# A change to a kernel

A Trainium2 kernel in Tile for eight cores. Each change is traced through the code before it is run; then its result is given, and at the end why.

## The reference

~~~python
import numpy as np
import jax
import jax.numpy as jnp
def _softmax(x, axis=-1):
    return jax.nn.softmax(x, axis=axis)
def _gelu(x):
    return jax.nn.gelu(x, approximate=True)
def _silu(x):
    return jax.nn.silu(x)
def _sigmoid(x):
    return jax.nn.sigmoid(x)
def _layernorm(x, axis=-1, eps=1e-05):
    m = jnp.mean(x, axis=axis, keepdims=True)
    v = jnp.var(x, axis=axis, keepdims=True)
    return (x - m) / jnp.sqrt(v + eps)
def _scatter_add(tgt, idx, src, axis=0):
    return tgt.at[idx].add(src)
def _segment_sum(src, seg, n):
    return jax.ops.segment_sum(src, seg, n)
kernel_name = 'mk_adaln_ffn_d1_seqx_r4_7113fd'
def setup_float32(seed: int=0):
    np.random.seed(seed)
    _w = jnp.asarray
    def _rec_inputs():
        import jax
        import jax.numpy as jnp
        _rk = jax.random.key(0)
        x = -0.000125 + 0.9999 * jax.random.normal(jax.random.fold_in(_rk, 1), (128, 64, 256), jnp.float32)
        _lenS = 64 - jax.random.randint(jax.random.fold_in(_rk, 7), (128,), 0, max(1, 64 // 4) + 1, jnp.int32)
        _lenS2 = 64 - jax.random.randint(jax.random.fold_in(_rk, 8), (128,), 0, max(1, 64 // 4) + 1, jnp.int32)
        cond_1024 = -0.00493535 + 1.00056 * jax.random.normal(jax.random.fold_in(_rk, 11), (128, 256), jnp.float32)
        return (x, cond_1024)
    x, cond_1024 = _rec_inputs()
    def _L0_cond_setup():
        import jax, jax.numpy as jnp
        import numpy as np
        import math
        N, T, D, H = (64, 128, 256, 256)
        key = jax.random.key(0)
        k1, k2, k3, k4 = jax.random.split(key, 4)
        x = jax.random.normal(k1, (N, T, D), dtype=jnp.float32)
        h0 = jax.random.normal(k2, (N, H), dtype=jnp.float32)
        Wx = jax.random.normal(k3, (D, H), dtype=jnp.float32) / math.sqrt(D)
        Wh = jax.random.normal(k4, (H, H), dtype=jnp.float32) / math.sqrt(H)
        b = jnp.zeros((H,), dtype=jnp.float32)
        return {'x': x, 'h0': h0, 'Wx': Wx, 'Wh': Wh, 'b': b}
    _L0_cond_all = _L0_cond_setup()
    _L0_cond_in = {k: v for k, v in _L0_cond_all.items() if k in ('Wx', 'Wh', 'b')}
    del _L0_cond_all
    def _L0_ffn_setup():
        import jax, jax.numpy as jnp
        import numpy as np
        B, S, D, E = (2, 512, 256, 8)
        key = jax.random.key(0)
        ks = jax.random.split(key, 5)
        x = jax.random.normal(ks[0], (B, S, D), dtype=jnp.float32)
        router_w = jax.random.normal(ks[1], (E, D), dtype=jnp.float32) * 0.02
        router_b = jnp.zeros((E,), dtype=jnp.float32)
        expert_w = jax.random.normal(ks[2], (E, D, D), dtype=jnp.float32) * 0.02
        expert_b = jnp.zeros((E, D), dtype=jnp.float32)
        return {'x': x, 'router_w': router_w, 'router_b': router_b, 'expert_w': expert_w, 'expert_b': expert_b}
    _L0_ffn_all = _L0_ffn_setup()
    _L0_ffn_in = {k: v for k, v in _L0_ffn_all.items() if k in ('router_w', 'router_b', 'expert_w', 'expert_b')}
    del _L0_ffn_all
    return {'x': x, 'cond_1024': cond_1024, 'L0_cond_Wx': _L0_cond_in['Wx'], 'L0_cond_Wh': _L0_cond_in['Wh'], 'L0_cond_b': _L0_cond_in['b'], 'L0_ffn_router_w': _L0_ffn_in['router_w'], 'L0_ffn_router_b': _L0_ffn_in['router_b'], 'L0_ffn_expert_w': _L0_ffn_in['expert_w'], 'L0_ffn_expert_b': _L0_ffn_in['expert_b']}
def reference_float32(x, cond_1024, L0_cond_Wx, L0_cond_Wh, L0_cond_b, L0_ffn_router_w, L0_ffn_router_b, L0_ffn_expert_w, L0_ffn_expert_b):
    import jax
    import jax.numpy as jnp
    def _L0_cond_ref(x, h0, Wx, Wh, b):
        import jax, jax.numpy as jnp
        import numpy as np
        import math
        N, T, D, H = (64, 128, 256, 256)
        xW = jnp.einsum('ntd,dh->nth', x, Wx) + b
        def step(prev_h, xw_t):
            next_h = jnp.tanh(prev_h @ Wh + xw_t)
            return (next_h, next_h)
        _, hs = jax.lax.scan(step, h0, jnp.swapaxes(xW, 0, 1))
        return jnp.swapaxes(hs, 0, 1)
    def _L0_ffn_ref(x, router_w, router_b, expert_w, expert_b):
        import jax, jax.numpy as jnp
        import numpy as np
        B, S, D, E = (2, 512, 256, 8)
        logits = jnp.einsum('bsd,ed->bse', x, router_w) + router_b
        probs = jax.nn.softmax(logits, axis=-1)
        weights = jnp.max(probs, axis=-1)
        top1 = jnp.argmax(probs, axis=-1)
        y_all = jnp.einsum('bsd,eod->bseo', x, expert_w) + expert_b
        y = jnp.take_along_axis(y_all, top1[:, :, None, None], axis=2)[:, :, 0, :]
        out = y * weights[:, :, None]
        return out
    x = x + _L0_ffn_ref(_L0_cond_ref(x, cond_1024, L0_cond_Wx, L0_cond_Wh, L0_cond_b), L0_ffn_router_w, L0_ffn_router_b, L0_ffn_expert_w, L0_ffn_expert_b)
    return x
_drawn_inputs = setup_float32
def setup_float32(seed=0):
    import zlib
    import numpy as np
    out = dict(_drawn_inputs(seed))
    spreads = {'L0_cond_b': (0.0, 0.426),
     'L0_ffn_router_b': (0.0, 0.286),
     'L0_ffn_expert_b': (0.0, 0.457)}
    factors = {'cond_1024': 7.126}
    for name, (base, spread) in spreads.items():
        noise = np.random.default_rng([zlib.crc32(name.encode()), seed]).standard_normal(out[name].shape)
        drawn = base * np.exp(spread * noise) if base else spread * noise
        out[name] = jnp.asarray(drawn.astype(out[name].dtype))
    for name, factor in factors.items():
        out[name] = (out[name] * factor).astype(out[name].dtype)
    return out
def setup_inputs():
    return {k: jnp.asarray(v).astype(jnp.bfloat16) for k, v in setup_float32(0).items()}
def reference(**inputs):
    out = reference_float32(**{k: v.astype(jnp.float32) for k, v in inputs.items()})
    return jax.tree.map(lambda v: v.astype(jnp.bfloat16), out)
~~~

## The kernel

This version passes the check below.

~~~python
from contextlib import ExitStack
import concourse.bass as bass
import concourse.tile as tile
from concourse import mybir
from concourse.libnrt import get_dma_mask_from_physical, logical_to_physical_core_id, PhysicalAddress
from concourse.masks import make_identity
BF = mybir.dt.bfloat16
F32 = mybir.dt.float32
U32 = mybir.dt.uint32
AF = mybir.ActivationFunctionType
ALU = mybir.AluOpType
ET = mybir.EngineType
N, T, D, E = 16, 64, 256, 8
TB = 8
HS = 3
NB = T // TB
def input_shard_spec():
    ax = ("core_a", "core_b", "hbm")
    return {"x": (ax, None, None), "cond_1024": (ax, None)}
def kernel(tc, ins, outs):
    nc = tc.nc
    x, h0 = ins["x"], ins["cond_1024"]
    Wx, Wh, bvec = ins["L0_cond_Wx"], ins["L0_cond_Wh"], ins["L0_cond_b"]
    rw, rb = ins["L0_ffn_router_w"], ins["L0_ffn_router_b"]
    ew, eb = ins["L0_ffn_expert_w"], ins["L0_ffn_expert_b"]
    out = outs[0]
    with ExitStack() as st:
        cpool = st.enter_context(tc.sbuf_pool(name="const", bufs=1))
        wpool = st.enter_context(tc.sbuf_pool(name="work", bufs=2))
        mpool = st.enter_context(tc.sbuf_pool(name="mask", bufs=4))
        pacc = st.enter_context(tc.psum_pool(name="pacc", bufs=2))
        pmo = st.enter_context(tc.psum_pool(name="pmo", bufs=2))
        pmk = st.enter_context(tc.psum_pool(name="pmk", bufs=1))
        pms = st.enter_context(tc.psum_pool(name="pms", bufs=1))
        xs = cpool.tile([128, NB, D], BF, name="xs")
        xv = x.rearrange("n (b t) d -> b t n d", t=TB)
        wh = cpool.tile([128, 2, 256], BF, name="wh")
        wx = cpool.tile([128, 2, 256], BF, name="wx")
        h0s = cpool.tile([128, D], BF, name="h0s")
        brow = cpool.tile([128, 256], BF, name="brow")
        rrow = cpool.tile([128, E], BF, name="rrow")
        ebp = cpool.tile([128, D], BF, name="ebp")
        rws = cpool.tile([128, D], BF, name="rws")
        ews = [cpool.tile([128, 2, D], BF, name=f"ews{e}") for e in range(E)]
        ones = cpool.tile([128, 128], BF, name="ones")
        ident = cpool.tile([128, 128], BF, name="ident")
        zer = cpool.tile([128, 512], BF, name="zer")
        iota = cpool.tile([128, E], F32, name="iota")
        iotap = cpool.tile([128, 1], F32, name="iotap")
        iota8 = cpool.tile([128, E, 128], BF, name="iota8")
        bcol = cpool.tile([128, 2], F32, name="bcol")
        warm = cpool.tile([1, 8], F32, name="warm")
        nc.sync.dma_start(out=xs[:, 0, :], in_=xv[0])
        nc.vector.memset(zer[:], 0.0)
        nc.vector.memset(h0s[:], 0.0)
        nc.gpsimd.dma_start(out=h0s[0:N, :], in_=h0[:, :])
        nc.vector.memset(brow[:], 0.0)
        nc.vector.memset(warm[:], 0.0)
        nc.vector.memset(rrow[:], 0.0)
        nc.vector.memset(rws[:], 0.0)
        nc.vector.memset(ones[:], 0.0)
        nc.vector.memset(ones[0:1, :], 1.0)
        nc.vector.memset(ebp[:], 0.0)
        make_identity(nc, ident[:])
        nc.gpsimd.iota(iota[:], pattern=[[1, E]], base=0, channel_multiplier=0,
                       allow_small_or_imprecise_dtypes=True)
        nc.gpsimd.iota(iotap[:], pattern=[[0, 1]], base=0, channel_multiplier=1,
                       allow_small_or_imprecise_dtypes=True)
        nc.gpsimd.iota(iota8[:], pattern=[[1, E], [0, 128]], base=0, channel_multiplier=0,
                       allow_small_or_imprecise_dtypes=True)
        def load_x(eng, b):
            eng.dma_start(out=xs[:, b, :], in_=xv[b])
        nc.sync.dma_start(out=wx[:], in_=Wx.rearrange("(k p) h -> p k h", p=128))
        nc.scalar.dma_start(out=wh[:], in_=Wh.rearrange("(k p) h -> p k h", p=128))
        nc.sync.dma_start(out=brow[0:1, :], in_=bvec.rearrange("(o h) -> o h", o=1))
        def load_e(e):
            nc.sync.dma_start(out=ews[e][:], in_=ew[e].rearrange("(c p) d -> p c d", p=128))
        load_e(0)
        load_e(1)
        load_x(nc.sync, 1)
        for e in range(2, E):
            load_e(e)
        for b in range(2, NB):
            load_x(nc.sync, b)
        nc.gpsimd.dma_start(out=rws[0:E, :], in_=rw[:, :])
        nc.gpsimd.dma_start(out=rrow[0:1, :], in_=rb.rearrange("(o h) -> o h", o=1))
        nc.gpsimd.dma_start(out=ebp[0:E, :], in_=eb[:, :])
        nc.scalar.activation(out=warm[:], in_=warm[:], func=AF.Tanh)
        hT = [cpool.tile([128, 2, 128], BF, name=f"hT{b}") for b in range(NB)]
        h0T = cpool.tile([128, 2, N], BF, name="h0T")
        xTa = cpool.tile([128, 2, HS * N], BF, name="xTa")
        xT = [cpool.tile([128, 2, 128], BF, name=f"xT{b}") for b in range(2)]
        ewT = [cpool.tile([128, 2, D], BF, name=f"ewT{e}") for e in range(E)]
        rwT = cpool.tile([128, 2, E], BF, name="rwT")
        mine = [cpool.tile([128, D], BF, name=f"mine{b}") for b in range(NB)]
        stage = nc.dram_tensor("stage", [8 * N, T, D], BF)
        sv = stage[:, :, :].rearrange("(r n) (b t) d -> b r t n d", n=N, t=TB)
        stage6 = cpool.tile([128, TB, D], BF, name="stage6")
        acc = {}
        S = {}
        def XT(b, k):
            def f():
                if k == 0:
                    S[b, "xp"] = pmk.tile([128, 2, 128], BF, name="mk")
                nc.tensor.transpose(S[b, "xp"][:, k, :], xs[:, b, k * 128:(k + 1) * 128], ident[:])
            return f
        def XC(b, eng):
            def f():
                if eng is nc.scalar:
                    nc.scalar.copy(out=xT[b % 2][:], in_=S[b, "xp"][:])
                else:
                    eng.tensor_copy(xT[b % 2][:], S[b, "xp"][:])
            return f
        def AI(b, m):
            def f():
                a = acc[b, m] = pacc.tile([128, 128], F32, name=f"acc{m}")
                nc.scalar.activation(out=a[:], in_=zer[:, 0:128], func=AF.Identity, bias=bcol[:, m:m + 1])
            return f
        def XP(b, m, k, n=128):
            def f():
                st = b in ("a", 0, 1) and k == 0
                if st:
                    acc[b, m] = pacc.tile([128, 128], F32, name=f"acc{m}")
                src = xTa if b == "a" else xT[b % 2]
                nc.tensor.matmul(acc[b, m][:, 0:n], wx[:, k, m * 128:(m + 1) * 128], src[:, k, 0:n],
                                 start=st, stop=False, skip_group_check=True)
            return f
        def XB(b, m, n=128):
            def f():
                nc.tensor.matmul(acc[b, m][:, 0:n], brow[:, m * 128:(m + 1) * 128], ones[:, 0:n],
                                 start=False, stop=False, skip_group_check=True)
            return f
        def DM(key, n):
            def f():
                if key not in S:
                    S[key] = pmo.tile([128, D], F32, name="mo")
                for _ in range(n):
                    nc.tensor.matmul(S[key][:, 0:128], zer[:, 0:128], zer[:, 0:128], start=True, stop=True,
                                     skip_group_check=True)
            return f
        def BC():
            p = pms.tile([128, 2], F32, name="misc")
            for m in range(2):
                nc.tensor.matmul(p[:, m:m + 1], brow[:, m * 128:(m + 1) * 128], ones[:, 0:1],
                                 start=True, stop=True, skip_group_check=True)
            nc.vector.tensor_copy(bcol[:], p[:])
        def WT(e):
            def f():
                p = pmo.tile([128, 2, 256], BF, name="mo")
                for k in range(2):
                    for c in range(2):
                        nc.tensor.transpose(p[:, k, c * 128:(c + 1) * 128],
                                            ews[e][:, c, k * 128:(k + 1) * 128], ident[:])
                nc.vector.tensor_copy(ewT[e][:], p[:])
            return f
        def WR():
            p = pms.tile([128, 2, 128], BF, name="misc")
            for k in range(2):
                nc.tensor.transpose(p[:, k, :], rws[:, k * 128:(k + 1) * 128], ident[:])
            nc.vector.tensor_copy(rwT[:], p[:, :, 0:E])
        def LG(b):
            def f():
                p = pms.tile([128, E], F32, name="misc")
                for k in range(2):
                    nc.tensor.matmul(p[:], hT[b][:, k, :], rwT[:, k, :], start=(k == 0), stop=False)
                nc.tensor.matmul(p[:], ones[:], rrow[:], start=False, stop=True)
                v8 = wpool.tile([128, 8], F32, name="v8")
                i8 = wpool.tile([128, 8], U32, name="i8")
                ib = wpool.tile([128, 1], BF, name="ib")
                ex = wpool.tile([128, E], F32, name="ex")
                nc.vector.max(out=v8[:], in_=p[:])
                nc.vector.max_index(out=i8[:], in_max=v8[:], in_values=p[:])
                nc.vector.tensor_copy(ib[:], i8[:, 0:1])
                S[b, "ex"], S[b, "ib"] = ex, ib
                if b >= NB - 3:
                    i1 = wpool.tile([128, 1], F32, name="i1")
                    oh = wpool.tile([128, E], F32, name="oh")
                    nc.vector.tensor_copy(i1[:], i8[:, 0:1])
                    nc.vector.tensor_scalar(oh[:], iota[:], i1[:], None, op0=ALU.is_equal)
                    S[b, "oh"] = oh
                nc.vector.tensor_scalar(ex[:], v8[:], v8[:, 0:1], None, op0=ALU.subtract)
            return f
        def EX(b):
            def f():
                ss = wpool.tile([128, 1], F32, name="ss")
                w = wpool.tile([128, 1], F32, name="w")
                ex = S[b, "ex"]
                nc.scalar.activation(out=ex[:], in_=ex[:], func=AF.Exp, accum_out=ss[:])
                nc.vector.reciprocal(w[:], ss[:])
                S[b, "w"] = w
            return f
        def K(b, copy=True):
            def f():
                mk = pms.tile([128, 128], F32, name="misc")
                nc.tensor.matmul(mk[:], S[b, "ib"][:].to_broadcast([128, 128]), ident[:], start=True, stop=True)
                if not copy:
                    S[b, "ix"] = mk
                    return
                ix = S[b, "ix"] = wpool.tile([128, 128], BF, name="ix")
                nc.scalar.copy(out=ix[:], in_=mk[:])
            return f
        def OT(b, eng=nc.vector):
            def f():
                o = wpool.tile([128, 128], BF, name="ohT")
                eng.tensor_scalar(o[:], S[b, "ix"][:], iotap[:], None, op0=ALU.is_equal)
                S[b, "ohT"] = o
            return f
        def EQ(b, lo, hi):
            def f():
                n = hi - lo
                mq = mpool.tile([128, n, 128], BF, name=f"mq{lo}")
                nc.vector.tensor_tensor(out=mq[:], in0=S[b, "ix"][:].unsqueeze(1).to_broadcast([128, n, 128]),
                                        in1=iota8[:, lo:hi, :], op=ALU.is_equal)
                for e in range(lo, hi):
                    S[b, "mq", e] = (mq, e - lo)
            return f
        def MH(b, e, n=2, eng=nc.vector):
            def f():
                mq, i = S[b, "mq", e]
                mh = mpool.tile([128, 2, n, 128], BF, name=f"mh{e}_{n}")
                eng.tensor_tensor(
                    out=mh[:],
                    in0=hT[b][:].unsqueeze(2).to_broadcast([128, 2, n, 128]),
                    in1=mq[:, i:i + n, :].unsqueeze(1).to_broadcast([128, 2, n, 128]), op=ALU.mult)
                for j in range(n):
                    S[b, "mh", e + j] = (mh, j)
            return f
        def MX(b, e):
            def f():
                mh = mpool.tile([128, 2, 1, 128], BF, name=f"mx{e}")
                nc.vector.scalar_tensor_tensor(out=mh[:, :, 0, :],
                                               in0=S[b, "ix"][:].unsqueeze(1).to_broadcast([128, 2, 128]),
                                               scalar=float(e), in1=hT[b][:], op0=ALU.is_equal, op1=ALU.mult)
                S[b, "mh", e] = (mh, 0)
            return f
        def MO(b):
            if (b, "mo") not in S:
                S[b, "mo"] = pmo.tile([128, D], F32, name="mo")
                S[b, "new"] = True
            new, S[b, "new"] = S[b, "new"], False
            return S[b, "mo"], new
        def MB(b, lo, hi):
            def f():
                mo, new = MO(b)
                nc.tensor.matmul(mo[:, lo:hi], S[b, "ohT"][:], ebp[:, lo:hi],
                                 start=new, stop=False, skip_group_check=True)
            return f
        def M(b, i):
            def f():
                e, k = i // 2, i % 2
                mh, j = S[b, "mh", e]
                mo, new = MO(b)
                nc.tensor.matmul(mo[:], mh[:, k, j, :], ewT[e][:, k, :],
                                 start=new, stop=(i == 15), skip_group_check=True)
            return f
        def EP(b):
            def f():
                nc.vector.scalar_tensor_tensor(out=mine[b][:], in0=S[b, "mo"][:], scalar=S[b, "w"][:],
                                               in1=xs[:, b, :], op0=ALU.mult, op1=ALU.add)
            return f
        def Ms(b, lo, hi):
            return [M(b, i) for i in range(lo, hi)] if b >= 0 else []
        def SY(b, e, ks=range(2)):
            def f():
                if ks[0]:
                    pass
                elif e < 2 + 2 * (b == NB - 1) and b >= NB - 2:
                    S[b, "y", e] = pacc.tile([128, D], F32, name=f"acc{e % 2}")
                else:
                    S[b, "y", e] = pmk.tile([128, D], F32, name="mk")
                for k in ks:
                    nc.tensor.matmul(S[b, "y", e][:], hT[b][:, k, :], ewT[e][:, k, :], start=(k == 0), stop=(k == 1))
            return f
        def SZ(b, e):
            def f():
                z = S[b, "z", e] = wpool.tile([128, D], BF, name=f"z{e}")
                nc.scalar.activation(out=z[:], in_=S[b, "y", e][:], func=AF.Copy, scale=S[b, "oh"][:, e:e + 1])
            return f
        def ZS(b, i, j, o, eng=nc.vector):
            def f():
                t = S[b, "z", o] = wpool.tile([128, D], BF, name=f"z{o}")
                eng.tensor_tensor(out=t[:], in0=S[b, "z", i][:], in1=S[b, "z", j][:], op=ALU.add)
            return f
        def ZA(b, i):
            def f():
                A = S[b, "A"] = wpool.tile([128, D], F32, name="A")
                nc.vector.scalar_tensor_tensor(out=A[:], in0=S[b, "z", i][:], scalar=S[b, "w"][:], in1=xs[:, b, :],
                                               op0=ALU.mult, op1=ALU.add)
            return f
        def EA(b):
            def f():
                nc.vector.scalar_tensor_tensor(out=mine[b][:], in0=S[b, "mo"][:], scalar=S[b, "w"][:],
                                               in1=S[b, "A"][:], op0=ALU.mult, op1=ALU.add)
            return f
        M6 = [8, 9, 10, 11, 12, 13, 14, 15, 6, 7]
        def sched(b):
            s = [[] for _ in range(TB)]
            p, pp = b - 1, b - 2
            if b == 0:
                s[0] += [XT(0, 0), XT(0, 1), XC(0, nc.vector)]
                s[1] += [BC, WT(0)]
                s[2] += [XP(0, m, k) for m in range(2) for k in range(2)] + [XB(0, m) for m in range(2)]
                s[3] += [XT(1, 0), WT(1)]
                s[4] += [XT(1, 1), XC(1, nc.scalar), WT(2)]
                s[5] += [WT(3), XP(1, 0, 0), XP(1, 0, 1)]
                s[6] += [WR, WT(4), XP(1, 1, 0)]
                s[7] += [XP(1, 1, 1), XB(1, 0), XB(1, 1), WT(5)]
                return s
            if b == NB - 1:
                m6 = iter([M(p, i) for i in M6[:8]])
                nx = lambda n: [next(m6) for _ in range(n)]
                s[0] += [LG(p)] + Ms(pp, 10, 12)
                s[1] += Ms(pp, 12, 15)
                s[2] += [SY(p, 0, [0]), K(p), SY(p, 0, [1]), EQ(p, 4, 6), MH(p, 4), EQ(p, 6, 8), EQ(p, 3, 4), MH(p, 6),
                         MH(p, 3, 1), OT(p, nc.gpsimd)]
                s[3] += [SY(p, 1), SZ(p, 0)] + Ms(pp, 15, 16)
                s[4] += [SY(p, 2), SZ(p, 1), ZS(p, 0, 1, 4, nc.gpsimd), MB(pp, 0, 256), EA(pp)]
                s[5] += [SZ(p, 2)] + nx(3)
                s[6] += nx(3) + [ZS(p, 2, 4, 5), EX(p)]
                s[7] += nx(2)
                return s
            s[0] += [LG(p), AI(b + 1, 0)] + Ms(pp, 8, 10)
            s[1] += [XT(b + 1, 0), XT(b + 1, 1), XC(b + 1, nc.scalar)] + Ms(pp, 10, 12)
            s[2] += [K(p)] + Ms(pp, 12, 14)
            if b < NB - 2:
                s[2] += [EQ(p, 0, 2), MH(p, 0), EQ(p, 2, 4), MH(p, 2)]
            else:
                s[2] += [EQ(p, 1, 4), MH(p, 1, 1), MH(p, 2)]
            s[2] += [EQ(p, 4, 8), MH(p, 4), MH(p, 6, eng=nc.gpsimd), OT(p, nc.gpsimd)]
            s[3] += [XP(b + 1, 0, 0), XP(b + 1, 0, 1), AI(b + 1, 1)] + Ms(pp, 14, 16)
            s[4] += [EX(p)]
            if b == 1:
                for e in range(6, E):
                    s[e - 6] += [WT(e)]
                s[3] += [DM((0, "mo"), 3)]
                s[4] += [DM((0, "mo"), 2)]
                S[0, "new"] = True
            if pp >= 0:
                s[4] += [MB(pp, 0, 256), EP(pp)]
            if b == NB - 2:
                s[4] += [SY(p, 0, [0])]
            s[4] += [XP(b + 1, 1, 0), XP(b + 1, 1, 1)]
            if b < NB - 2:
                s[5] += Ms(p, 0, 3)
                s[6] += Ms(p, 3, 6)
                s[7] += Ms(p, 6, 8)
            else:
                s[5] += [SY(p, 0, [1])] + Ms(p, 2, 4)
                s[6] += Ms(p, 4, 7) + [SZ(p, 0)]
                s[7] += Ms(p, 7, 10) + [ZA(p, 0)]
            return s
        ov = out.rearrange("(r n) (b t) d -> b t n r d", n=N, t=TB)
        def send(b):
            rows = lambda ranks: slice(ranks[0] * N, (ranks[-1] + 1) * N)
            cols = slice(b * TB, (b + 1) * TB)
            groups = [(b, range(1, 8), 1)] if b != NB - 2 else [(NB, range(6, 8), 1), (b, range(1, 6), TB)]
            for arm in tc.SwitchCoreId(engines=[ET.Pool, ET.SP], n=128):
                rank = arm.logical % 8
                base = arm.logical - rank
                phys = lambda r: logical_to_physical_core_id(base + r, arm.node_id_4)
                if rank == 0:
                    cc.wait_entry_barrier(synchronizes=[])
                    nc.sync.dma_start(out=ov[b, :, :, 0, :], in_=mine[b][:])
                    for sem, ranks, n in groups:
                        tot = n * sum(get_dma_mask_from_physical(phys(r), arm.pa.phys).bit_count() for r in ranks)
                        src = stage[rows(ranks), cols, :] if n == 1 else stage6[rows(ranks)]
                        cc.wait_inc(cc.sems[sem], tot, acquire=[src])
                        nc.sync.dma_start(out=out[rows(ranks), cols, :], in_=src)
                else:
                    dst = phys(0)
                    mask = get_dma_mask_from_physical(arm.pa.phys, dst)
                    tgt = PhysicalAddress.from_phys(dst, node_id=arm.node_id_4)
                    sem, _, n = next(g for g in groups if rank in g[1])
                    if n == 1:
                        pieces = [(sv[b, rank], mine[b][:])]
                    else:
                        pieces = [(stage6[rank * N:(rank + 1) * N, t], mine[b][t * N:(t + 1) * N, :])
                                  for t in range(TB)]
                    for d, m in pieces:
                        cc.remote_dma(d, m, remote_sem=cc.sems[sem],
                                      pid=tgt.pnc, routing_id=tgt.rid, dma_engine_mask=mask)
        with tc.collective(replica_groups=[list(range(8))], shared_outs=[stage[:, :, :], stage6[:]], sems=NB + 1) as cc:
            with tc.manual_schedule(engines={ET.PE, ET.Activation, ET.DVE}):
                d = S["d"] = pmo.tile([128, 512], F32, name="mo")
                for _ in range(6):
                    nc.tensor.matmul(d[:], zer[:, 0:128], zer[:], start=True, stop=True)
                DM("d", 2)()
                p = pmk.tile([128, 2, HS * N], F32, name="mk")
                for k in range(2):
                    nc.tensor.matmul(p[:, k, :], xs[:, 0, k * 128:(k + 1) * 128], ident[:, 0:HS * N],
                                     start=True, stop=True, skip_group_check=True)
                nc.vector.tensor_copy(xTa[:], p[:])
                p = pms.tile([128, 2, N], F32, name="misc")
                for k in range(2):
                    nc.tensor.matmul(p[:, k, :], h0s[:, k * 128:(k + 1) * 128], ident[:, 0:N],
                                     start=True, stop=True, skip_group_check=True)
                nc.vector.tensor_copy(h0T[:], p[:])
                DM("d", 2)()
                for m in range(2):
                    for k in range(2):
                        XP("a", m, k, HS * N)()
                for m in range(2):
                    XB("a", m, HS * N)()
                for b in range(NB):
                    side = sched(b)
                    for t in range(TB):
                        if t == 0:
                            src = (lambda k: h0T[:, k, :]) if b == 0 else (lambda k: hT[b - 1][:, k, 112:128])
                        else:
                            src = lambda k: hT[b][:, k, (t - 1) * N:t * N]
                        sl = slice(t * N, (t + 1) * N)
                        ac = [acc["a" if b == 0 and t < HS else b, m] for m in range(2)]
                        for m in range(2):
                            for k in range(2):
                                nc.tensor.matmul(ac[m][:, sl], wh[:, k, m * 128:(m + 1) * 128], src(k),
                                                 start=False, stop=False, skip_group_check=True)
                            nc.scalar.activation(out=hT[b][:, m, sl], in_=ac[m][:, sl], func=AF.Tanh)
                        for f in side[t]:
                            f()
                    if b >= 2:
                        send(b - 2)
                b = NB - 1
                def ZI(b, e):
                    def f():
                        mo, new = MO(b)
                        nc.tensor.matmul(mo[:], ident[:], S[b, "z", e][:], start=new, stop=False,
                                         skip_group_check=True)
                    return f
                tail = [LG(b), SY(b, 0)] + [M(b - 1, i) for i in M6[8:]] + [MB(b - 1, 0, 256), ZI(b - 1, 5)]
                tail += [K(b, copy=False), MX(b, 5), EP(b - 1), lambda: send(b - 1), MX(b, 6), MX(b, 7), OT(b)]
                tail += [SZ(b, 0)]
                for e in range(1, 5):
                    tail += [SY(b, e), SZ(b, e)]
                tail += [ZS(b, 2, 3, 5), EX(b)] + Ms(b, 10, 12) + [ZI(b, 0), ZI(b, 1)] + Ms(b, 12, 16)
                tail += [MB(b, 0, 256), ZI(b, 5), ZI(b, 4), EP(b)]
                for f in tail:
                    f()
                send(b)
~~~

## The check

Each version is built for the chip and then run in the instruction-level simulator with its race detector on. The run must end, and the outputs must be finite and agree with the reference within bounds. A version can fail by a data race, a semaphore race, a deadlock, NaN or inf, wrong values, a read of memory that it has not written, or a refusal by the build. The simulator fills memory that was never written with NaN and refuses most reads of bytes that still belong to an earlier tile. Tile gives a tile its slot at its first write; tiles of one tag take their slots in the order in which the code first writes them, while other ready work may be reordered; a deadlock over slots is found when the kernel is built. The race detector takes semaphore waits and drains, with what follows from them, as order. Queue order serves between TensorE's matmuls and transposes, except in the row-tile case below; on another engine it does not order a compute instruction's write after an earlier compute instruction's read, whatever the distance. It also counts as data races, when nothing orders them, two engines on one PSUM bank and 32-partition quadrant, reads included; two matmuls from different row tiles of one tiling mode into one bank and quadrant; and two Pool instructions in which different Q7 cores both read or both write the same 16 partitions, the cores being counted from each operand's start partition. A wait on an engine's compute instruction covers its earlier compute instructions. Most reads of SBUF or PSUM bytes last written under another tensor's name are refused, padding included.

## Change 1, to the kernel above

~~~diff
--- before.py
+++ after.py
@@ -14,6 +14,7 @@
 TB = 8
 HS = 3
 NB = T // TB
+NS = [0] * (NB - 4) + [1, 2, 4, 4]
 def input_shard_spec():
     ax = ("core_a", "core_b", "hbm")
     return {"x": (ax, None, None), "cond_1024": (ax, None)}
@@ -45,7 +46,7 @@
         ones = cpool.tile([128, 128], BF, name="ones")
         ident = cpool.tile([128, 128], BF, name="ident")
         zer = cpool.tile([128, 512], BF, name="zer")
-        iota = cpool.tile([128, E], F32, name="iota")
+        iotau = cpool.tile([128, E], U32, name="iotau")
         iotap = cpool.tile([128, 1], F32, name="iotap")
         iota8 = cpool.tile([128, E, 128], BF, name="iota8")
         bcol = cpool.tile([128, 2], F32, name="bcol")
@@ -62,8 +63,7 @@
         nc.vector.memset(ones[0:1, :], 1.0)
         nc.vector.memset(ebp[:], 0.0)
         make_identity(nc, ident[:])
-        nc.gpsimd.iota(iota[:], pattern=[[1, E]], base=0, channel_multiplier=0,
-                       allow_small_or_imprecise_dtypes=True)
+        nc.gpsimd.iota(iotau[:], pattern=[[1, E]], base=0, channel_multiplier=0)
         nc.gpsimd.iota(iotap[:], pattern=[[0, 1]], base=0, channel_multiplier=1,
                        allow_small_or_imprecise_dtypes=True)
         nc.gpsimd.iota(iota8[:], pattern=[[1, E], [0, 128]], base=0, channel_multiplier=0,
@@ -170,15 +170,14 @@
                 ex = wpool.tile([128, E], F32, name="ex")
                 nc.vector.max(out=v8[:], in_=p[:])
                 nc.vector.max_index(out=i8[:], in_max=v8[:], in_values=p[:])
+                nc.vector.tensor_scalar(ex[:], v8[:], v8[:, 0:1], None, op0=ALU.subtract)
                 nc.vector.tensor_copy(ib[:], i8[:, 0:1])
                 S[b, "ex"], S[b, "ib"] = ex, ib
-                if b >= NB - 3:
-                    i1 = wpool.tile([128, 1], F32, name="i1")
+                if NS[b]:
                     oh = wpool.tile([128, E], F32, name="oh")
-                    nc.vector.tensor_copy(i1[:], i8[:, 0:1])
-                    nc.vector.tensor_scalar(oh[:], iota[:], i1[:], None, op0=ALU.is_equal)
+                    nc.vector.tensor_tensor(out=oh[:], in0=iotau[:], in1=i8[:, 0:1].to_broadcast([128, E]),
+                                            op=ALU.is_equal)
                     S[b, "oh"] = oh
-                nc.vector.tensor_scalar(ex[:], v8[:], v8[:, 0:1], None, op0=ALU.subtract)
             return f
         def EX(b):
             def f():
@@ -260,14 +259,11 @@
             return f
         def Ms(b, lo, hi):
             return [M(b, i) for i in range(lo, hi)] if b >= 0 else []
-        def SY(b, e, ks=range(2)):
-            def f():
-                if ks[0]:
-                    pass
-                elif e < 2 + 2 * (b == NB - 1) and b >= NB - 2:
-                    S[b, "y", e] = pacc.tile([128, D], F32, name=f"acc{e % 2}")
-                else:
-                    S[b, "y", e] = pmk.tile([128, D], F32, name="mk")
+        def SY(b, e, bank, ks=(0, 1)):
+            def f():
+                if ks[0] == 0:
+                    S[b, "y", e] = (pacc.tile([128, D], F32, name=bank) if bank[:3] == "acc" else
+                                    (pmk if bank == "mk" else pmo).tile([128, D], F32, name=bank))
                 for k in ks:
                     nc.tensor.matmul(S[b, "y", e][:], hT[b][:, k, :], ewT[e][:, k, :], start=(k == 0), stop=(k == 1))
             return f
@@ -292,7 +288,6 @@
                 nc.vector.scalar_tensor_tensor(out=mine[b][:], in0=S[b, "mo"][:], scalar=S[b, "w"][:],
                                                in1=S[b, "A"][:], op0=ALU.mult, op1=ALU.add)
             return f
-        M6 = [8, 9, 10, 11, 12, 13, 14, 15, 6, 7]
         def sched(b):
             s = [[] for _ in range(TB)]
             p, pp = b - 1, b - 2
@@ -307,53 +302,61 @@
                 s[7] += [XP(1, 1, 1), XB(1, 0), XB(1, 1), WT(5)]
                 return s
             if b == NB - 1:
-                m6 = iter([M(p, i) for i in M6[:8]])
-                nx = lambda n: [next(m6) for _ in range(n)]
-                s[0] += [LG(p)] + Ms(pp, 10, 12)
-                s[1] += Ms(pp, 12, 15)
-                s[2] += [SY(p, 0, [0]), K(p), SY(p, 0, [1]), EQ(p, 4, 6), MH(p, 4), EQ(p, 6, 8), EQ(p, 3, 4), MH(p, 6),
-                         MH(p, 3, 1), OT(p, nc.gpsimd)]
-                s[3] += [SY(p, 1), SZ(p, 0)] + Ms(pp, 15, 16)
-                s[4] += [SY(p, 2), SZ(p, 1), ZS(p, 0, 1, 4, nc.gpsimd), MB(pp, 0, 256), EA(pp)]
-                s[5] += [SZ(p, 2)] + nx(3)
-                s[6] += nx(3) + [ZS(p, 2, 4, 5), EX(p)]
-                s[7] += nx(2)
+                s[0] += [LG(p), M(pp, 13), M(pp, 14)]
+                s[1] += [M(pp, 15), MB(pp, 0, 256), EA(pp), SY(p, 0, "acc0", [0])]
+                s[2] += [K(p), SY(p, 0, "acc0", [1]), SY(p, 1, "acc1", [0])]
+                s[2] += [EQ(p, 4, 6), MH(p, 4), EQ(p, 6, 8), MH(p, 6), OT(p, nc.gpsimd)]
+                s[3] += [EX(p), SY(p, 1, "acc1", [1]), SY(p, 2, "mk"), SZ(p, 0)]
+                s[4] += [SY(p, 3, "mo"), SZ(p, 1), ZS(p, 0, 1, 4, nc.gpsimd)]
+                s[5] += Ms(p, 8, 11) + [SZ(p, 2)]
+                s[6] += [M(p, 11), MB(p, 0, 256), M(p, 12), SZ(p, 3), ZS(p, 2, 3, 5), ZS(p, 4, 5, 6), ZA(p, 6)]
+                s[7] += Ms(p, 13, 16)
                 return s
-            s[0] += [LG(p), AI(b + 1, 0)] + Ms(pp, 8, 10)
-            s[1] += [XT(b + 1, 0), XT(b + 1, 1), XC(b + 1, nc.scalar)] + Ms(pp, 10, 12)
-            s[2] += [K(p)] + Ms(pp, 12, 14)
-            if b < NB - 2:
-                s[2] += [EQ(p, 0, 2), MH(p, 0), EQ(p, 2, 4), MH(p, 2)]
-            else:
-                s[2] += [EQ(p, 1, 4), MH(p, 1, 1), MH(p, 2)]
-            s[2] += [EQ(p, 4, 8), MH(p, 4), MH(p, 6, eng=nc.gpsimd), OT(p, nc.gpsimd)]
-            s[3] += [XP(b + 1, 0, 0), XP(b + 1, 0, 1), AI(b + 1, 1)] + Ms(pp, 14, 16)
-            s[4] += [EX(p)]
+            L = iter([M(pp, i) for i in range(2 * NS[pp] + 9, 16)] + [MB(pp, 0, 256)] if pp >= 0 else [])
+            nx = lambda n: [f for _, f in zip(range(n), L)]
+            s[0] += [LG(p), AI(b + 1, 0)] + nx(2)
+            s[1] += [XT(b + 1, 0), XT(b + 1, 1), XC(b + 1, nc.scalar)] + nx(2)
+            s[2] += [K(p)] + nx(2)
             if b == 1:
                 for e in range(6, E):
                     s[e - 6] += [WT(e)]
                 s[3] += [DM((0, "mo"), 3)]
                 s[4] += [DM((0, "mo"), 2)]
                 S[0, "new"] = True
-            if pp >= 0:
-                s[4] += [MB(pp, 0, 256), EP(pp)]
-            if b == NB - 2:
-                s[4] += [SY(p, 0, [0])]
+            n = NS[p]
+            if pp >= 0 and n == 2:
+                s[2] += [EA(pp)]
+            if n == 0:
+                s[2] += [EQ(p, 0, 2), MH(p, 0), EQ(p, 2, 4), MH(p, 2)]
+            elif n == 1:
+                s[2] += [EQ(p, 1, 4), MH(p, 1, 1), MH(p, 2)]
+            else:
+                s[2] += [EQ(p, 2, 4), MH(p, 2)]
+            s[2] += [EQ(p, 4, 8), MH(p, 4), MH(p, 6, eng=nc.gpsimd), OT(p, nc.gpsimd)]
+            s[3] += [XP(b + 1, 0, 0), XP(b + 1, 0, 1), AI(b + 1, 1)]
+            s[4] += [EX(p)]
+            if n < 2:
+                s[3] += nx(2)
+                if pp >= 0:
+                    s[4] += [EP(pp)]
+                if n:
+                    s[4] += [SY(p, 0, "mk")]
+                    s[6] += [SZ(p, 0), ZA(p, 0)]
+            else:
+                s[3] += [SY(p, 0, "mk")]
+                s[4] += [SY(p, 1, "mo")]
+                s[5] += [SZ(p, 0)]
+                s[6] += [SZ(p, 1), ZS(p, 0, 1, 2, nc.gpsimd)]
+                s[7] += [ZA(p, 2)]
             s[4] += [XP(b + 1, 1, 0), XP(b + 1, 1, 1)]
-            if b < NB - 2:
-                s[5] += Ms(p, 0, 3)
-                s[6] += Ms(p, 3, 6)
-                s[7] += Ms(p, 6, 8)
-            else:
-                s[5] += [SY(p, 0, [1])] + Ms(p, 2, 4)
-                s[6] += Ms(p, 4, 7) + [SZ(p, 0)]
-                s[7] += Ms(p, 7, 10) + [ZA(p, 0)]
+            for i in range(3):
+                s[5 + i] = Ms(p, 2 * n + 3 * i, 2 * n + 3 * i + 3) + s[5 + i]
             return s
         ov = out.rearrange("(r n) (b t) d -> b t n r d", n=N, t=TB)
         def send(b):
             rows = lambda ranks: slice(ranks[0] * N, (ranks[-1] + 1) * N)
             cols = slice(b * TB, (b + 1) * TB)
-            groups = [(b, range(1, 8), 1)] if b != NB - 2 else [(NB, range(6, 8), 1), (b, range(1, 6), TB)]
+            groups = [(b, range(1, 8), 1)]
             for arm in tc.SwitchCoreId(engines=[ET.Pool, ET.SP], n=128):
                 rank = arm.logical % 8
                 base = arm.logical - rank
@@ -426,13 +429,12 @@
                         nc.tensor.matmul(mo[:], ident[:], S[b, "z", e][:], start=new, stop=False,
                                          skip_group_check=True)
                     return f
-                tail = [LG(b), SY(b, 0)] + [M(b - 1, i) for i in M6[8:]] + [MB(b - 1, 0, 256), ZI(b - 1, 5)]
-                tail += [K(b, copy=False), MX(b, 5), EP(b - 1), lambda: send(b - 1), MX(b, 6), MX(b, 7), OT(b)]
-                tail += [SZ(b, 0)]
-                for e in range(1, 5):
-                    tail += [SY(b, e), SZ(b, e)]
-                tail += [ZS(b, 2, 3, 5), EX(b)] + Ms(b, 10, 12) + [ZI(b, 0), ZI(b, 1)] + Ms(b, 12, 16)
-                tail += [MB(b, 0, 256), ZI(b, 5), ZI(b, 4), EP(b)]
+                tail = [LG(b), EA(b - 1), lambda: send(b - 1), EX(b), SY(b, 0, "acc0"), SY(b, 1, "acc1"),
+                        SY(b, 2, "acc0", [0]), K(b, copy=False)]
+                tail += [MX(b, e) for e in range(4, E)] + [OT(b)]
+                tail += [SZ(b, 0), SZ(b, 1), SY(b, 2, "acc0", [1]), SZ(b, 2), SY(b, 3, "acc1"), SZ(b, 3)]
+                tail += [ZS(b, 0, 1, 4, nc.gpsimd)] + Ms(b, 8, 14) + [ZI(b, 4)] + Ms(b, 14, 16)
+                tail += [ZI(b, 2), ZI(b, 3), MB(b, 0, 256), EP(b)]
                 for f in tail:
                     f()
                 send(b)
~~~

### Trace

1. Hunks in order.
 - `NS = [0]*(NB-4) + [1,2,4,4]`: NB = 8, so NS = [0,0,0,0,1,2,4,4].
 - `iota` F32 becomes `iotau` U32, written by a gpsimd iota without the imprecise flag.
 - LG: `ex` moves up; `i1` is gone; `oh` comes from a `tensor_tensor` on two U32 inputs.
 - SY takes a bank name: acc0/acc1 (pacc), mk (pmk), mo (pmo).
 - M6 is removed; sched for b = 7 and for 1..6 is rewritten.
 - send: the `stage6` group and the `sems[NB]` group are gone.
 - The tail is rewritten.

2. PSUM banks. pacc has acc0, acc1 at bufs 2 = 4; pmo mo = 2; pmk mk = 1; pms misc = 1. That is 8 banks, and no new tag appears. A [128,256] F32 tile is 1 KiB. Space is unchanged.

3. `oh`: in0 `iotau[:]` and in1 `i8[:, 0:1].to_broadcast([128, E])`, both U32 in SBUF from partition 0. The output is F32 with `is_equal`. Values are 0..7, exact in fp32. Is the iota legal as U32? The output is U32, not a small or imprecise dtype, so the flag is not needed. The later use is `scale=S[b,"oh"][:, e:e+1]`, F32, as before.

4. Work tags (bufs 2). wpool `z{e}`: which names are reused? b=5 (p=4, n=1): SZ(4,0) writes z0 and ZA(4,0) writes A. b=6 (p=5, n=2): z0, z1, then ZS(5,0,1,2) writes z2, then ZA(5,2) writes A. b=7 (p=6): z0, z1, z4, z2, z3, z5, z6, A. Tail: z0, z1, z2, z3, z4. z3 and z6 are new, [128,256] BF each: 512 B x 2 = 1 KiB per tag. `iota`/`i1` savings are small.
 SBUF: xs 4 KiB, ews 8 KiB, ewT 8 KiB, hT 4 KiB, mine 4 KiB, stage6 4 KiB, iota8 2 KiB; masks mq/mh run at 4 bufs. mh names: mh0_2, mh2_2, mh4_2, mh6_2, each 1 KiB x 4. All far under 208 KiB.

5. Which M indices run for each block? M(b,i) uses e = i//2. The blocks are as follows.
 - p=0..3, n=0: s[5..7] run Ms(p, 0..9) as 3+3+3. Next iteration L starts at 2*0+9 = 9 and runs 9..15 then MB: 8 items.
 - nx draws 2 in each of s[0], s[1], s[2], and s[3] when n < 2: 8 items. All are drawn for pp=0..3 at b=2..5, where NS[p] = 0,0,0,1. At b=5, p=4, n=1 < 2: drawn.
 - pp=4 at b=6: L = 11..15 + MB = 6 items, drawn by three nx(2). Here n = NS[5] = 2, so the s[3] draw is absent, and `if pp >= 0 and n == 2: s[2] += [EA(pp)]` closes mo after MB.
 - pp=4 before that, at b=5: Ms(4, 2..10) covers i=2..10, and SY covers expert 0. Experts 1..7 are i=2..15. Complete.
 - pp=5 at b=6: 2*2 = 4, so Ms(5, 4..12). At b=7: M 13, 14, 15, MB, EA. Complete.
 - p=6 at b=7: Ms 8..10, 11, MB, 12, 13..15 cover experts 4..7, SY covers 0..3, and EA(6) is in the tail. Complete.
 - p=7: SY 0..3, MX 4..7, M 8..15.

 The stop flag falls at i=15 while MB follows (in every block but 6) with stop=False and group checking skipped; `last_mm` acts as 0x0 by the Trainium skill's PSUM page.

6. EP against EA. At b=2..5 EP(pp) for pp=0..3 has n=0 and no A. EA for 4, 5, 6 uses A with ZA(4,0), ZA(5,2), ZA(6,6). Sums: z2 = z0+z1 for p=5. For p=6: z4 = z0+z1, z5 = z2+z3, z6 = z4+z5, A = z6*w + x. EA then adds mo*w. For b=7: z4 = z0+z1 then ZI 4, 2, 3. Correct, bf16 rounding only.
 Does w exist at each use? EX(4) is at b=5 s[4], ZA(4) at s[6]. EX(5) is at b=6 s[4], ZA at s[7]. EX(6) is at b=7 s[3]. EX(7) is in the tail before EP. EP(pp) at b=5 s[4] for pp=3 follows EX(p=4), whose w is the second of two slots; w(3) still lives in the other slot. For b=6, EX(5) needs w(3)'s slot, whose last reader EP(3) is at b=5. At b=7, EX(6) at s[3] takes w(4)'s slot, read by EA(4) at b=6 s[2]. EX(7) takes w(5)'s slot, read by EA(5) at b=7 s[1]. Closed by `tail = [LG(b), EA(b - 1), ... EX(b)`.

7. Start flag `new`. `MO(b)` allocates at its first call. For p=4, M(4,2) is first and start=True. For p=6, M(6,8). For b=7, M(7,8). For p=0, DM((0,"mo"),3) allocates S[0,"mo"], and `S[0,"new"] = True` is set when sched runs. The order inside s[3]: WT at s[0], s[1] for e=6, 7, DM at s[3], s[4], Ms at s[5]. With key (0,"mo") in S, MO finds it and new is True. Now `s[5+i] = Ms(...) + s[5+i]`: at b=1 fine.

8. Slots of pmo mo (2), in order of writes: d, WT0..7, mo(0), mo(1), ... At b=6: mo(4) is live until s[2] EA(4). SY(5,1,"mo") at b=6 s[4] takes a slot: the slots hold mo(3) (ended by EP(3) at b=5) and mo(4) (ended at s[2]). Order: mo(3), mo(4), y(5,1), mo(5). y(5,1) takes mo(3)'s slot; mo(5) at s[5] takes mo(4)'s slot, whose reader EA(4) is at s[2]. Good.
 At b=7: SY(6,3,"mo") at s[4] takes y(5,1)'s slot, read by SZ(5,1) at b=6 s[6]. mo(6) at s[5] takes mo(5)'s slot, read by EA(5) at b=7 s[1]. Tail: mo(7) takes y(6,3)'s slot, read by SZ(6,3) at s[6]. No cycle.

9. pmk mk (1). b=5: XT(6) at s[1], XC, SY(4,0,"mk") at s[4], SZ at s[6]. b=6: XT(7) at s[1], SY(5,0,"mk") at s[3], SZ at s[5]. b=7: SY(6,2,"mk") at s[3], SZ(6,2) at s[5]. Each waits on an earlier reader in program order. Clean.

10. pacc slots. In b=7 acc0 SY(6,0) at s[1]: slots hold acc(6,0) and acc(7,0), the latter live through b=7. acc(6,0) was last read at b=6 t=7. AI(b+1,·) is issued for b <= 6, so acc(7) was first written at b=6. SY(6,0,"acc0") thus takes acc(6,0)'s slot. SY(6,1,"acc1") at s[2] takes acc(6,1)'s. Tail: y(7,0) acc0 rotates to acc(7,0) or y(6,0); both are finished: SZ(6,0) at s[3], acc(7,0) at t=7. Then y(7,2) "acc0" partial [0] is issued before K, and its second half after SZ(7,0).
 Order of acc0: y(6,0), y(7,0), y(7,2). With acc(7,0) live until t=7, y(7,0) takes whichever is free, y(7,2) the other. Neither needs SZ(7,0). y(7,1) and y(7,3) in acc1 are the same. No deadlock.

11. SY split and interleaving: SY(6,0,[0]) at s[1], `start=(k==0)`, `[1]` at s[2] after K. Between them are K's matmul into misc and recurrence matmuls into other banks. No other start hits that bank. The group stays open, but in its own bank.

12. misc (1): LG's p, then K's mk, copied by `nc.scalar.copy`. In the tail K(7, copy=False) leaves ix in PSUM misc, read by MX 4..7 and OT on DVE. `in0` PSUM and `in1` hT in SBUF: a single PSUM tensor input. LG's p is read by max and max_index before K writes. Fine.

13. Masks. For n=1: `EQ(p,1,4)` gives mq for 1..3; MH(p,1,1), MH(p,2) cover 1, 2, 3. For n=2: EQ(2,4), MH(2). EQ(4,8) covers MH 4 and MH 6. For p=6: EQ(4,6), EQ(6,8), MH 4, MH 6. Is the tag mq4 shared by n=4 and n=2? The slot is sized to the maximum, as before. The name `mq2` already occurred. MH(b,2) at n=1 reads `mq, i = S[b,"mq",2]`, i = 1, slice 1:3. Good. GpSimd gets MH(6) with SBUF operands only; ZS on gpsimd has z operands in SBUF.
 OT with Pool: `S[b,"ix"]` in SBUF as copy=True. In the tail OT uses vector, as ix is PSUM. Legal.

14. mh slots (4 deep) in manual schedule: MH for p at b, M for p through b+1. Depth 4 suffices.
 wpool `ohT` (2): OT(p) at b, MB(p) at b+1 s[3] at the latest. OT(7) takes ohT(5)'s slot, read at b=7 s[1]. ix(2): K(p) at b takes the slot from p-2. Fine. `ex` and `ib` likewise.

15. `A` (bufs 2): fine. Does `z2` at p=5 from gpsimd, then z2 at p=6 by scalar, meet a slot hazard? Two slots. z2(7) takes z2(5)'s, read by ZA(5,2) at b=6 s[7]. z4: p=6, p=7 only. z0: 4, 5, 6, 7; z0(6) takes z0(4)'s, read by ZA(4,0). z0(7) takes z0(5)'s, read by ZS at b=6. Good.

16. Send. `stage6` is still a shared out, and the sems list has NB+1 entries. groups is always `(b, range(1,8), 1)`, so `next(g ...)` finds rank 1..7. Wait total: n=1 times the bit counts, matching one remote_dma per rank. send(b-2) at b=7 covers 5, whose `mine[5]` is written by EA(5) at s[1]. Tail sends 6 after EA(6), then 7. Is an unused `stage6` and `sems[8]` refused? Both are declared only; whether the collective builder objects to a shared tile never written, read or released is on no printed line. No send lands in `stage6` now; whether it still gets a slot is open. `shared_outs=[..., stage6[:]]` names its address across cores before any write on rank 0. In the passing code, local writes to it also never occurred on rank 0: arrivals were remote, acquired by `wait_inc`. The verdict cannot rest on that.

17. `wait_entry_barrier` is called in each send by rank 0 as before. `else` branch for n != 1 is dead code.

18. Manual order of cross-engine dependencies, b=7 s[3]: EX(6) puts `activation` on ex(6) on Act, after LG(6) on DVE at s[0]. SZ(6,0) needs SY(6,0) k=1 at s[2]. s[6]: ZS(2,3,5) on DVE after SZ(6,3); ZS(4,5,6) needs gpsimd z4 from s[4]; ZA(6). Nothing points forward. In the tail, gpsimd z4 feeds ZI(4) on PE after Ms(8..13), while mx masks are on DVE earlier. EX(7) Act precedes SY's. K(7) on PE follows SY(2,[0]); MX needs K. No cycle.
 EA(6) reads mo(6) after M(6,15) at s[7], with MB at s[6] earlier in the same group. Good.

19. Bank conflicts: each PSUM tile has its own bank, and Tile serialises same-bank engine pairs. `EA(pp)` in s[2] at b=6 reads mo(4), one bank, while PE writes others.
 Is the row tile different anywhere? All matmuls use K=128.

20. Weighing: the coverage count, the slot rotation and the start flags all close. The riskiest new access is `SY(p,1,"mo")` in pmo, closed by `s[2] += [EA(pp)]` preceding mo(5). Unseen builder behaviour for the idle `stage6` and the U32 compare remains a residual doubt. The forecast is a pass.

Verdict before the run: it passes the check (chance of passing: 77 in 100).

### Result

The version passed the check.

## Why change 1 passed

A near version gave wrong values:

~~~text
AssertionError: relative error 3.738763e-02 > 2e-2
assert 0.037387626392987046 < 0.02
~~~

From that version to this one:

~~~diff
--- before.py
+++ after.py
@@ -314,5 +314,5 @@
                 return s
             L = iter([M(pp, i) for i in range(2 * NS[pp] + 9, 16)] + [MB(pp, 0, 256)] if pp >= 0 else [])
-            nx = lambda n: [f for f, _ in zip(L, range(n))]
+            nx = lambda n: [f for _, f in zip(range(n), L)]
             s[0] += [LG(p), AI(b + 1, 0)] + nx(2)
             s[1] += [XT(b + 1, 0), XT(b + 1, 1), XC(b + 1, nc.scalar)] + nx(2)
~~~

The line that decides is the helper that deals the leftover matmuls of block `pp` over the steps of block `pp + 2`: `nx = lambda n: [f for _, f in zip(range(n), L)]`. `zip` asks its first argument first. With `range(n)` first, the third request ends before `L` is touched, so `nx(2)` takes exactly two closures. This rule comes from the code, as Python evaluates it.

In the near version `zip(L, range(n))` takes a third closure from `L`, finds the range empty and throws that closure away. For `pp` 0 to 3, `L` holds M 9 to 15 and MB: the first call returns 9, 10 and loses 11; the second returns 12, 13 and loses 14; the third returns 15 and MB. Half the contraction of experts 5 and 7 vanishes. For `pp` 4, `L` holds M 11 to 15 and MB: 13 and MB are lost, so half of expert 6 and every token's expert bias are missing. The sums stay finite and nothing waits on a matmul that was never issued. That fits `relative error 3.738763e-02 > 2e-2` with no other symptom. In the passing version eight and six closures are all issued.

On a chip. No chip run of this version is shown, and a pass in the simulator leaves that open.

The trace in hindsight. The forecast was right. Step 5 decided it, by counting that every product is issued; but "nx draws 2" was taken for granted, and the order of the `zip` arguments, on which that count rests, was not tested.

Step 4 is false in "z3 and z6 are new": the old tail ran `SZ(b, e)` for e from 1 to 4, so z3 existed and only z6 is new. The same step counts a saving for `iota`, though `iotau` is as large and only `i1` goes, and its list of mh names leaves out `mh1_1`, which `MH(p, 1, 1)` makes; the space still suffices. Step 6 is false in "Closed by `tail = [LG(b), EA(b - 1)": that EA reads w(6); the slot of w(5) is freed by `EA(pp)` in s[1] of the last block.

Step 16 left open whether an idle `stage6` gets a slot. The result settles that the build accepts the idle tile, not whether it has a slot, and that the U32 compare in step 3 gives right values.

To carry over. When a schedule is dealt out from a shared iterator by a helper, check which `zip` argument is drawn first and count the items that each call consumes, not only those it returns. Then list the accumulation terms issued per block against the full set.
